# Row-maximum handling moved into the trip that computes the natural scores, with the transposed maxima in a shared PSUM bank

A Trainium2 kernel in raw Bass, reviewed for correctness before it was run.

## The reference

~~~python
import numpy as np
import jax
import jax.numpy as jnp
def _softmax(x, axis=-1):
    return jax.nn.softmax(x, axis=axis)
def _gelu(x):
    return jax.nn.gelu(x, approximate=True)
def _silu(x):
    return jax.nn.silu(x)
def _sigmoid(x):
    return jax.nn.sigmoid(x)
def _layernorm(x, axis=-1, eps=1e-05):
    m = jnp.mean(x, axis=axis, keepdims=True)
    v = jnp.var(x, axis=axis, keepdims=True)
    return (x - m) / jnp.sqrt(v + eps)
def _scatter_add(tgt, idx, src, axis=0):
    return tgt.at[idx].add(src)
def _segment_sum(src, seg, n):
    return jax.ops.segment_sum(src, seg, n)
kernel_name = 'mk_flamingo_gated_d1_seqx_r8_5c1ed3'
def setup_inputs(seed: int=0):
    np.random.seed(seed)
    _w = jnp.asarray
    def _rec_inputs():
        import jax
        import jax.numpy as jnp
        _rk = jax.random.key(seed)
        x = -0.0002928 + 1 * jax.random.normal(jax.random.fold_in(_rk, 1), (32, 128, 128), jnp.float32)
        _lenS = 128 - jax.random.randint(jax.random.fold_in(_rk, 7), (32,), 0, max(1, 128 // 4) + 1, jnp.int32)
        _lenS2 = 128 - jax.random.randint(jax.random.fold_in(_rk, 8), (32,), 0, max(1, 128 // 4) + 1, jnp.int32)
        _ctx_1024P = jax.random.normal(jax.random.fold_in(_rk, 11), (32, 16, 128), jnp.float32)
        _ctx_1024c = jax.random.dirichlet(jax.random.fold_in(_rk, 511), 0.3 * jnp.ones((16,), jnp.float32), (32, 128))
        _ctx_1024t = jnp.einsum('bsk,bkd->bsd', _ctx_1024c, _ctx_1024P)
        _ctx_1024t = _ctx_1024t * jax.lax.rsqrt(jnp.mean(jnp.square(_ctx_1024t)) + 1e-12) * 0.953939
        ctx_1024 = -1.39393e-06 + 0.999914 * (_ctx_1024t + 0.3 * jax.random.normal(jax.random.fold_in(_rk, 611), (32, 128, 128), jnp.float32))
        _validS = jnp.arange(128)[None, :] < _lenS[:, None]
        _validS2 = jnp.arange(128)[None, :] < _lenS2[:, None]
        _causal = jnp.tril(jnp.ones((128, 128), dtype=bool))
        mask_BxSxS2_bk1 = jnp.broadcast_to(_validS2[:, None, :], (32, 128, 128))
        _g = jax.random.normal(jax.random.fold_in(_rk, 9001), (2, 1), jnp.float32)
        _g = jnp.sign(_g) * jnp.maximum(jnp.abs(_g), 1.0) + (_g == 0) * 1.0
        g_xattn = _g[0]
        g_ffn = _g[1]
        return (x, ctx_1024, mask_BxSxS2_bk1, g_xattn, g_ffn)
    x, ctx_1024, mask_BxSxS2_bk1, g_xattn, g_ffn = _rec_inputs()
    def _L0_xattn_setup():
        import jax, jax.numpy as jnp
        import numpy as np
        B, S, D, H = (2, 256, 128, 16)
        HD = D // H
        def _split_heads(x):
            b, s, _ = x.shape
            return x.reshape(b, s, H, HD).transpose(0, 2, 1, 3)
        key = jax.random.key(seed)
        ks = jax.random.split(key, 12)
        scale = 1.0 / np.sqrt(D)
        inp = {'query': jax.random.normal(ks[0], (B, S, D), jnp.float32), 'key': jax.random.normal(ks[1], (B, S, D), jnp.float32), 'value': jax.random.normal(ks[2], (B, S, D), jnp.float32), 'mask': jnp.broadcast_to(jnp.triu(jnp.ones((S, S), jnp.bool_), k=1), (B, S, S)), 'Wq': jax.random.normal(ks[3], (D, D), jnp.float32) * scale, 'bq': jnp.zeros((D,), jnp.float32), 'Wk': jax.random.normal(ks[4], (D, D), jnp.float32) * scale, 'bk': jnp.zeros((D,), jnp.float32), 'Wv': jax.random.normal(ks[5], (D, D), jnp.float32) * scale, 'bv': jnp.zeros((D,), jnp.float32), 'Wo': jax.random.normal(ks[6], (D, D), jnp.float32) * scale, 'bo': jnp.zeros((D,), jnp.float32)}
        return inp
    _L0_xattn_all = _L0_xattn_setup()
    _L0_xattn_in = {k: v for k, v in _L0_xattn_all.items() if k in ('Wq', 'bq', 'Wk', 'bk', 'Wv', 'bv', 'Wo', 'bo')}
    del _L0_xattn_all
    def _L0_ffn_setup():
        import jax, jax.numpy as jnp
        import numpy as np
        MAX_THRESHOLD = 0.125
        key = jax.random.key(seed)
        ks = jax.random.split(key, 5)
        B, S, D, FF, E = (2, 256, 128, 512, 8)
        sd = 1.0 / np.sqrt(D)
        sf = 1.0 / np.sqrt(FF)
        return {'inputs': jax.random.normal(ks[0], (B, S, D), dtype=jnp.float32), 'Wg': jax.random.normal(ks[1], (D, E), dtype=jnp.float32) * sd, 'bg': jnp.zeros((E,), dtype=jnp.float32), 'Wt': jax.random.normal(ks[2], (D, 1), dtype=jnp.float32) * sd, 'bt': jnp.zeros((1,), dtype=jnp.float32), 'W1': jax.random.normal(ks[3], (E, D, FF), dtype=jnp.float32) * sd, 'b1': jnp.zeros((E, FF), dtype=jnp.float32), 'W2': jax.random.normal(ks[4], (E, FF, D), dtype=jnp.float32) * sf, 'b2': jnp.zeros((E, D), dtype=jnp.float32)}
    _L0_ffn_all = _L0_ffn_setup()
    _L0_ffn_in = {k: v for k, v in _L0_ffn_all.items() if k in ('Wg', 'bg', 'Wt', 'bt', 'W1', 'b1', 'W2', 'b2')}
    del _L0_ffn_all
    return {'x': x, 'ctx_1024': ctx_1024, 'mask_BxSxS2_bk1': mask_BxSxS2_bk1, 'g_xattn': g_xattn, 'g_ffn': g_ffn, 'L0_xattn_Wq': _L0_xattn_in['Wq'], 'L0_xattn_bq': _L0_xattn_in['bq'], 'L0_xattn_Wk': _L0_xattn_in['Wk'], 'L0_xattn_bk': _L0_xattn_in['bk'], 'L0_xattn_Wv': _L0_xattn_in['Wv'], 'L0_xattn_bv': _L0_xattn_in['bv'], 'L0_xattn_Wo': _L0_xattn_in['Wo'], 'L0_xattn_bo': _L0_xattn_in['bo'], 'L0_ffn_Wg': _L0_ffn_in['Wg'], 'L0_ffn_bg': _L0_ffn_in['bg'], 'L0_ffn_Wt': _L0_ffn_in['Wt'], 'L0_ffn_bt': _L0_ffn_in['bt'], 'L0_ffn_W1': _L0_ffn_in['W1'], 'L0_ffn_b1': _L0_ffn_in['b1'], 'L0_ffn_W2': _L0_ffn_in['W2'], 'L0_ffn_b2': _L0_ffn_in['b2']}
def reference(x, ctx_1024, mask_BxSxS2_bk1, g_xattn, g_ffn, L0_xattn_Wq, L0_xattn_bq, L0_xattn_Wk, L0_xattn_bk, L0_xattn_Wv, L0_xattn_bv, L0_xattn_Wo, L0_xattn_bo, L0_ffn_Wg, L0_ffn_bg, L0_ffn_Wt, L0_ffn_bt, L0_ffn_W1, L0_ffn_b1, L0_ffn_W2, L0_ffn_b2):
    import jax
    import jax.numpy as jnp
    def _L0_xattn_ref(query, key, value, mask, Wq, bq, Wk, bk, Wv, bv, Wo, bo):
        import jax, jax.numpy as jnp
        import numpy as np
        B, S, D, H = (2, 256, 128, 16)
        HD = D // H
        def _split_heads(x):
            b, s, _ = x.shape
            return x.reshape(b, s, H, HD).transpose(0, 2, 1, 3)
        q = _split_heads(query @ Wq.T + bq)
        k = _split_heads(key @ Wk.T + bk)
        v = _split_heads(value @ Wv.T + bv)
        scores = jnp.einsum('bhqd,bhkd->bhqk', q, k) / jnp.sqrt(jnp.float32(HD))
        scores = jnp.where(mask[:, None, :, :], jnp.finfo(scores.dtype).min, scores)
        attn = jax.nn.softmax(scores, axis=-1)
        ctx = jnp.einsum('bhqk,bhkd->bhqd', attn, v)
        merged = ctx.transpose(0, 2, 1, 3).reshape(query.shape[0], -1, D)
        out = merged @ Wo.T + bo
        return out
    def _L0_ffn_ref(inputs, Wg, bg, Wt, bt, W1, b1, W2, b2):
        import jax, jax.numpy as jnp
        import numpy as np
        MAX_THRESHOLD = 0.125
        x = inputs.reshape(-1, inputs.shape[-1])
        gate = jax.nn.softmax(x @ Wg + bg, axis=-1)
        thr = jax.nn.sigmoid(x @ Wt + bt) * MAX_THRESHOLD
        adapted = gate - thr
        mask = (adapted >= 0).astype(x.dtype)
        w = adapted * mask
        s = jnp.sum(w, axis=-1, keepdims=True)
        s = jnp.where(s == 0, jnp.ones_like(s), s)
        w = w / s
        h = jax.nn.gelu(jnp.einsum('td,edf->etf', x, W1) + b1[:, None, :])
        eo = jnp.einsum('etf,efd->etd', h, W2) + b2[:, None, :]
        out = jnp.einsum('te,etd->td', w, eo)
        return out.reshape(inputs.shape)
    x = x + jnp.tanh(g_xattn[0]) * _L0_xattn_ref(_layernorm(x, axis=-1), ctx_1024, ctx_1024, mask_BxSxS2_bk1, L0_xattn_Wq, L0_xattn_bq, L0_xattn_Wk, L0_xattn_bk, L0_xattn_Wv, L0_xattn_bv, L0_xattn_Wo, L0_xattn_bo)
    x = x + jnp.tanh(g_ffn[0]) * _L0_ffn_ref(_layernorm(x, axis=-1), L0_ffn_Wg, L0_ffn_bg, L0_ffn_Wt, L0_ffn_bt, L0_ffn_W1, L0_ffn_b1, L0_ffn_W2, L0_ffn_b2)
    return x
_drawn_inputs = setup_inputs
def setup_inputs(seed=0):
    import zlib
    import numpy as np
    out = dict(_drawn_inputs(seed))
    spreads = {'L0_xattn_bq': (0.0, 0.363),
     'L0_xattn_bk': (0.0, 0.8),
     'L0_xattn_bv': (0.0, 0.1),
     'L0_xattn_bo': (0.0, 0.1),
     'L0_ffn_bg': (0.0, 0.365),
     'L0_ffn_b1': (0.0, 0.1),
     'L0_ffn_b2': (0.0, 0.1)}
    factors = {}
    for name, (base, spread) in spreads.items():
        noise = np.random.default_rng([zlib.crc32(name.encode()), seed]).standard_normal(out[name].shape)
        drawn = base * np.exp(spread * noise) if base else spread * noise
        out[name] = jnp.asarray(drawn.astype(out[name].dtype))
    for name, factor in factors.items():
        out[name] = (out[name] * factor).astype(out[name].dtype)
    return out
~~~

## The kernel before

This version passed the check below.

Parts that the change does not touch are left out, as marked.

~~~python
from contextlib import ExitStack
import concourse.bass as bass
from concourse import mybir
F32 = mybir.dt.float32
F32R = mybir.dt.float32r
BF16 = mybir.dt.bfloat16
U8 = mybir.dt.uint8
I32 = mybir.dt.int32
ALU = mybir.AluOpType
ACT = mybir.ActivationFunctionType
AX = mybir.AxisListType
P = 128
B, S, D = 32, 128, 128
H, HD = 16, 8
E, FF = 8, 512
TOK = B * S
GB = 2
GT = GB * S
NG = B // GB
SLABS, ROWS = 4, 4
COMBOS = 4
FC = FF // P
CH = E * FC
BT = 512
NB = TOK // BT
TPB = BT // P
LAG = 4
HBUF = 8
NGATE = E + 1
EPS = 1e-5
SCALE = float(HD) ** -0.5
MASKED = -(2.0 ** 126)
MAX_THRESHOLD = 0.125
NW = 2 * E
BANKS = [["merged", "p23", "x2T", "gate"],
         ["p01", "p67", "heads"],
         ["inputs", "wo", "p45", "v"]]
OF_CUR = {"heads"}
OF_PRV = {"merged", "wo", "x2T", "gate"}
def bank_of(what):
    return [what in order for order in BANKS].index(True)
def fills(what, it):
    prv, cur, nxt = it
    order = BANKS[bank_of(what)]
# ... lines 45 to 58 left out
def gated_block(nc, a):
# ... lines 60 to 62 left out
    with ctx:
        def sb(name, shape, dt, stack=ctx):
            return stack.enter_context(nc.sbuf_tensor(name, shape, dt))
        def sem(name):
            return ctx.enter_context(nc.semaphore(name))
# ... lines 68 to 150 left out
        scores = psum_a.enter_context(nc.psum_tensor("scores", [P, 4, 512], F32))
        misc = psum_a.enter_context(nc.psum_tensor("misc", [P, 3, 512], F32))
        heads = psum_a.enter_context(nc.psum_tensor("heads", [P, GB, GT], F32))
        psum_a.close()
        psum_b = ExitStack()
        ps_h = psum_b.enter_context(nc.psum_tensor("ps_h", [P, 4, BT], F32))
        ps_w = psum_b.enter_context(nc.psum_tensor("ps_w", [P, BT], F32))
        ps_t = psum_b.enter_context(nc.psum_tensor("ps_t", [P, TPB, D], F32))
        ps_y = psum_b.enter_context(nc.psum_tensor("ps_y", [P, 2, BT], F32))
        psum_b.close()
        psum_g = ExitStack()
        ps_wT = psum_g.enter_context(nc.psum_tensor("ps_wT", [P, 4, 1024], BF16))
# ... lines 163 to 190 left out
        probs_done = [sem("probs0_done"), sem("probs1_done")]
        pv_done = [sem("pv0_done"), sem("pv1_done")]
        headsT_done = sem("headsT_done")
        km_in = sem("km_in")
        kcur_in = sem("kcur_in")
        qm_in = sem("qm_in")
        max_in = sem("max_in")
        maxhigh_done = sem("maxhigh_done")
        max_done = sem("max_done")
        max_full = sem("max_full")
        maxT_done = sem("maxT_done")
        recip_done = sem("recip_done")
        biased_done = sem("biased_done")
        x1_done = sem("x1_done")
        stats2_done = sem("stats2_done")
        aggr2_done = sem("aggr2_done")
        var2_done = sem("var2_done")
        rstd2_done = sem("rstd2_done")
        x2n_done = sem("x2n_done")
        x2T_done = sem("x2T_done")
# ... lines 211 to 235 left out
        N_WTS = 14 * 16
        def settle(eng):
            eng.sem_inc(waited, 1)
        def misc_wait_full(eng, what, it):
            k = bank_of(what)
            eng.wait_ge(misc_full[k], fills(what, it))
        def misc_wait_read(eng, what, it):
            k = bank_of(what)
            eng.wait_ge(misc_read[k], fills(what, it))
        def misc_wait_free(eng, what, it):
            k = bank_of(what)
            n = fills(what, it)
            if not (isinstance(n, int) and n == 1):
                eng.wait_ge(misc_read[k], n - 1)
        def last_heads(it):
            prv, cur, nxt = it
# ... lines 252 to 254 left out
        def wait_count(eng, s, n):
            if not (isinstance(n, int) and n <= 0):
                eng.wait_ge(s, n)
        def fill_of(group, b, s):
            return group * (GB * SLABS // 2) + (b * (SLABS // 2) + s // 2 + 1)
        def loop(eng, body):
# ... lines 261 to 277 left out
        def _(sp):
            ctx_v = a["ctx"].rearrange("(g b p) d -> g p b d", p=P, b=GB)
            mask_v = a["mask"].rearrange("(g b) q k -> g q b k", b=GB)
            sp.dma_start(x_all[:, 0:GB, :], a["x"][0:GB * S, :].rearrange("(b p) d -> p b d", p=P)).then_inc(x_in, 16)
            sp.dma_start(ident[:], a["ident"]).then_inc(wts_in, 16)
            sp.dma_start(ctx_sb[:], ctx_v[0]).then_inc(ctx_in, 16)
            sp.dma_start(mask_words[:], mask_v[0]).then_inc(mask_in, 16)
# ... lines 285 to 293 left out
            sp.dma_start(wg_sb[:], a["wg"]).then_inc(wts_in, 16)
            sp.dma_start(bg_row[:], a["bg"].partition_broadcast(P)).then_inc(wts_in, 16)
            sp.dma_start(b1_sb[:], a["b1"]).then_inc(wts_in, 16)
            sp.dma_start(b2_sb[:], a["b2"]).then_inc(wts_in, 16)
            sp.dma_start(w_raw[:], a["w_ffn"][0]).then_inc(w_in, 16)
            sp.dma_start(x_all[:, GB:, :], a["x"][GB * S:, :].rearrange("(b p) d -> p b d", p=P)).then_inc(x_rest_in, 16)
            def body(prv, cur, nxt):
                it = (prv, cur, nxt)
                if nxt is not None:
                    dyn = prv is not None and not isinstance(prv, int)
                    ahead = cur + 2 if dyn else nxt + 1
                    at = bass.ds(ahead, 1) if dyn else ahead
                    misc_wait_full(sp, "inputs", it)
                    settle(sp)
                    sp.dma_start(ctx_sb[:], ctx_v[at]).then_inc(ctx_in, 16)
                if cur is not None:
                    sp.wait_ge(maxT_done, cur + 1)
                    settle(sp)
                    for j in range(2):
                        sp.dma_start(q_masked[24 + j:25 + j, :, :, :].rearrange("p s r q -> p (s r) q").bitcast(F32),
                                     maxT[H * j:H * j + H, :].bitcast(F32)).then_inc(max_in, 16)
                if nxt is not None:
                    misc_wait_read(sp, "p01", it)
                    settle(sp)
                    misc_wait_read(sp, "p23", it)
                    settle(sp)
                    if cur is not None:
                        sp.wait_ge(scoresN_full[1], fill_of(cur, GB - 1, SLABS - 1))
                        settle(sp)
                    else:
                        sp.wait_ge(pad_done, 2)
                    for r in range(ROWS):
                        rows = slice(32 * r, 32 * r + 32)
                        sp.dma_start(k_masked[rows, :, r, :].bitcast(F32), k_stack[rows, :, :].bitcast(F32)).then_inc(km_in, 16)
                    sp.wait_ge(wsplit_done, nxt + 1)
                    settle(sp)
                    sp.dma_start(w_raw[:], a["w_ffn"][at]).then_inc(w_in, 16)
                    misc_wait_read(sp, "p45", it)
                    settle(sp)
                    misc_wait_read(sp, "p67", it)
                    settle(sp)
                    if cur is not None:
                        sp.wait_ge(scoresT_full[1], fill_of(cur, GB - 1, SLABS - 1))
                        settle(sp)
                    sp.dma_start(k_cur[:].bitcast(F32), k_stack[:].bitcast(F32)).then_inc(kcur_in, 16)
                    for r in range(ROWS):
                        rows = slice(32 * r, 32 * r + 24)
                        sp.dma_start(q_masked[rows, :, r, :].bitcast(F32), q_stack[rows, :, :].bitcast(F32)).then_inc(qm_in, 16)
                    sp.wait_ge(maskcur_done, nxt + 1)
                    settle(sp)
                    sp.dma_start(mask_words[:], mask_v[at]).then_inc(mask_in, 16)
            loop(sp, body)
            out_v = a["out"].rearrange("(g t p) d -> g p t d", p=P, t=TPB)
            with sp.Fori(0, NB) as g:
                sp.wait_ge(t_read, g + 1)
                settle(sp)
                sp.dma_start(out_v[g], y_out[:]).then_inc(y_stored, 16)
            sp.wait_ge(y_stored, 16 * NB)
        @block.gpsimd
        def _(pool):
            nc.gpsimd.memset(power[:], -0.5).then_inc(const_pool, 1)
# ... lines 355 to 359 left out
            for n, (lo, hi) in enumerate(((0, GB), (GB, B))):
                pool.wait_ge(ln1_aggr, hi)
                nc.gpsimd.tensor_scalar(rstd[:, lo:hi], mean_var[:, lo:hi, 1], EPS, 1.0, ALU.add, ALU.mult).then_inc(ln1_pool, 1)
                pool.wait_ge(ln1_pool, 4 * n + 1)
                nc.gpsimd.tensor_tensor(rstd[:, lo:hi], rstd[:, lo:hi], power[:, lo:hi], ALU.pow).then_inc(ln1_pool, 1)
                pool.wait_ge(ln1_pool, 4 * n + 2)
                nc.gpsimd.tensor_tensor(shift[:, lo:hi], mean_var[:, lo:hi, 0], rstd[:, lo:hi], ALU.mult).then_inc(ln1_pool, 1)
                pool.wait_ge(ln1_pool, 4 * n + 3)
                nc.gpsimd.tensor_scalar(shift[:, lo:hi], shift[:, lo:hi], -1.0, 0.0, ALU.mult, ALU.add).then_inc(ln1_pool, 1)
                pool.wait_ge(ln1_pool, 4 * n + 4)
                if n == 0:
                    for b in range(GB):
                        nc.gpsimd.tensor_scalar(xn[:, b, :], x_all[:, b, :], rstd[:, b:b + 1], shift[:, b:b + 1],
                                                ALU.mult, ALU.add).then_inc(xn_done, 1)
                    pool.wait_ge(wts_in, N_WTS)
                    pool.wait_ge(qk_w_done, 1)
                    nc.gpsimd.tensor_scalar(bo_row[:], bo_row[:], tanh_g[:, 0:1], 0.0, ALU.mult, ALU.add).then_inc(const_pool, 1)
            def body(prv, cur, nxt):
                if nxt is not None:
                    if cur is not None:
                        last = {None: (None, None, 0), 0: (None, 0, 1)}.get(prv if prv is None or isinstance(prv, int) else "x")
                        k = bank_of("inputs")
                        pool.wait_ge(misc_full[k], fills("inputs", last) if last else (cur - 1) * len(BANKS[k]) + fills("inputs", (0, 0, 0)))
                        settle(pool)
                        ts = bass.ds(cur * GB + GB, GB)
# ... lines 385 to 388 left out
                        nc.gpsimd.tensor_tensor(xn[:], xn[:], shift[:, ts].unsqueeze(2).to_broadcast([P, GB, D]),
                                                ALU.add).then_inc(xn_done, GB)
                if cur is not None:
                    if prv is not None:
                        misc_wait_read(pool, "wo", (prv, cur, nxt))
                        settle(pool)
                    nc.gpsimd.tensor_tensor(x_biased[:], x_all[:, bass.ds(cur * GB, GB), :],
# ... lines 396 to 431 left out
            def body_b(g):
                for e in range(1, E):
                    pool.wait_ge(weighted_done, g * E + (e + 1))
                    if e > 1:
                        pool.wait_ge(added, g * (E - 1) + (e - 1))
                    nc.gpsimd.tensor_tensor(yT[:], yT[:], weighted[:, e % 2, :], ALU.add).then_inc(added, 1)
            loop_b(pool, body_b)
        @block.scalar
        def _(act):
            act.wait_ge(wts_in, N_WTS)
            nc.scalar.activation(tanh_g[:], gates[:], ACT.Tanh).then_inc(qk_w_done, 1)
            nc.scalar.activation(wqk_high[:, SLABS * P:], wqk_raw[:, SLABS * P:], ACT.Copy).then_inc(qk_w_done, 1)
            nc.scalar.activation(wqk_high[:, 0:SLABS * P], wqk_raw[:, 0:SLABS * P], ACT.Copy).then_inc(qk_w_done, 1)
            nc.scalar.activation(wv_high[:], wv_raw, ACT.Copy).then_inc(qk_w_done, 1)
            nc.scalar.activation(ident_b[:], ident[:], ACT.Copy).then_inc(const_act, 1)
            nc.scalar.activation(masked_ident[:], ident[:], ACT.Copy, scale=MASKED).then_inc(const_act, 1)
            def exp_slab(cur, b, s):
                act.wait_ge(scoresT_full[s % 2], fill_of(cur, b, s))
                wait_count(act, pv_done[s // 2], cur * GB + b)
                nc.scalar.activation(probs[:, s // 2, (s % 2) * 4 * S:(s % 2 + 1) * 4 * S], scores[:, s % 2, :],
                                     ACT.Exp, scale=SCALE).then_inc(scoresT_read[s % 2], 1)
            def body(prv, cur, nxt):
                it = (prv, cur, nxt)
                def parts(i):
                    what = f"p{i}{i + 1}"
                    misc_wait_full(act, what, it)
                    if i >= SLABS:
                        misc_wait_read(act, f"p{i - 4}{i - 3}", it)
                    for k in range(2):
                        nc.scalar.activation(part[:, (i + k) % 4, :], misc[:, bank_of(what), k * GT:(k + 1) * GT], ACT.Identity,
                                             scale=low_rows[:, i + k:i + k + 1],
                                             bias=bqk_low[:, i + k:i + k + 1]).then_inc(part_done, 1)
                if nxt is not None:
                    misc_wait_full(act, "inputs", it)
                    nc.scalar.activation(inT_high[:], misc[:, bank_of("inputs"), :], ACT.Copy).then_inc(high_done, 1)
                if prv is not None:
                    misc_wait_full(act, "merged", it)
                    nc.scalar.activation(mergedT[:], misc[:, bank_of("merged"), 0:GT], ACT.Copy).then_inc(misc_read[0], 1)
                if nxt is not None:
                    if cur is None:
                        act.wait_ge(bias_low_done, 1)
                    parts(0)
                if cur is not None:
                    act.wait_ge(max_full, cur + 1)
                    wait_count(act, max_in, cur * 32)
                    nc.scalar.activation(maxT[:], heads[0:2 * H, 0, :], ACT.Copy).then_inc(maxT_done, 1)
                if nxt is not None:
                    parts(2)
                if nxt is not None:
                    parts(4)
                    parts(6)
                if cur is not None:
                    for b in range(GB):
                        for s in range(SLABS):
                            exp_slab(cur, b, s)
                if prv is not None:
                    misc_wait_full(act, "x2T", it)
                    wait_count(act, x2low_done, prv)
                    nc.scalar.activation(x2T[:], misc[:, bank_of("x2T"), 0:GT], ACT.Copy).then_inc(misc_read[0], 1)
                if prv is not None:
                    misc_wait_read(act, "x2T", it)
                    nc.scalar.activation(x2_high[:, bass.ds(prv * GT, GT)], x2T[:], ACT.Copy).then_inc(x2high_done, 1)
                if cur is not None:
                    act.wait_ge(pv_done[1], cur * GB + GB)
                    nc.scalar.activation(headsT[:], heads[:], ACT.Copy).then_inc(headsT_done, 1)
            loop(act, body)
            act.wait_ge(g_dve, 2)
            nc.scalar.activation(g_exp[:], g_exp[:], ACT.Exp).then_inc(g_act, 1)
            nc.scalar.activation(g_thr[:], logits[:, :, E], ACT.Exp, scale=-1.0).then_inc(g_act, 1)
            act.wait_ge(wT_zeroed, 1)
            for q in range(4):
                act.wait_ge(g_full, q + 1)
                nc.scalar.activation(expert_wT[0:3 * E, 1024 * q:1024 * (q + 1)], ps_wT[0:3 * E, q, :], ACT.Copy).then_inc(g_copied, 1)
            wait_spare_loads(act)
            def body_b(g):
                for j in range(CH):
                    e = j // FC
                    act.wait_ge(h_full, g * CH + (j + 1))
                    wait_count(act, low2_done, g * CH + (j - HBUF + 1))
                    nc.scalar.activation(h_sb[:, j % HBUF, :], ps_h[:, j % 4, :], ACT.Gelu_apprx_tanh,
                                         bias=b1_sb[:, j:j + 1]).then_inc(h_done, 1)
                    if j % FC == 2:
                        act.wait_ge(wrow_full, g * E + (e + 1))
                        wait_count(act, weighted_done, g * E + (e - 1))
                        nc.scalar.activation(w_row[:, e % 2, :], ps_w[:], ACT.Copy).then_inc(wrow_done, 1)
            loop_b(act, body_b)
        @block.vector
        def _(dve):
            def ln1(lo, hi):
                for t in range(lo, hi):
                    nc.vector.bn_stats(stats[:, t, :], x_all[:, t, :]).then_inc(ln1_stats, 1)
                for t in range(lo, hi):
                    dve.wait_ge(ln1_stats, t + 1)
                    nc.vector.bn_aggr(mean_var[:, t, :], stats[:, t, :]).then_inc(ln1_aggr, 1)
            nc.vector.memset(q_masked[:].bitcast(F32), 0.0).then_inc(pad_done, 1)
            nc.vector.memset(k_masked[:].bitcast(F32), 0.0).then_inc(pad_done, 1)
            dve.wait_ge(x_in, 16)
            ln1(0, GB)
            dve.wait_ge(wts_in, N_WTS)
            nc.vector.tensor_tensor(bqk_low[:], bqk[:], low_rows[:], ALU.mult).then_inc(bias_low_done, 1)
            dve.wait_ge(qk_w_done, 4)
            nc.vector.tensor_tensor(wqk_low[:], wqk_raw, wqk_high[:].bitcast(F32), ALU.subtract).then_inc(qk_w_done, 1)
            nc.vector.tensor_tensor(wv_low[:], wv_raw, wv_high[:].bitcast(F32), ALU.subtract).then_inc(qk_w_done, 1)
            def max_slab(group, b, s):
                dve.wait_ge(scoresN_full[s % 2], fill_of(group, b, s))
                nc.vector.tensor_reduce(neg_max[:, b, ROWS * s:ROWS * s + ROWS],
                                        scores[:, 2 + s % 2, :].rearrange("p (r k) -> p r k", k=S),
                                        AX.X, ALU.max, negate=True).then_inc(scoresN_read[s % 2], 1)
            def body(prv, cur, nxt):
                it = (prv, cur, nxt)
                def stacks(i):
                    k = bank_of(f"p{i}{i + 1}")
                    dve.wait_ge(part_done, nxt * (2 * SLABS) + (i + 2))
                    for j in (i, i + 1):
                        dst = (k_stack if j < SLABS else q_stack)[:, j % SLABS, :]
                        ins = nc.vector.scalar_tensor_tensor(dst, misc[:, k, (j - i) * GT:(j - i + 1) * GT], bqk[:, j:j + 1],
                                                             part[:, j % 4, :].bitcast(F32), ALU.add, ALU.subtract)
                    ins.then_inc(misc_read[k], 1)
                if nxt is not None:
                    dve.wait_ge(high_done, nxt + 1)
                    nc.vector.tensor_tensor(inT_low[:], misc[:, bank_of("inputs"), :], inT_high[:].bitcast(F32),
                                            ALU.subtract).then_inc(misc_read[2], 1)
                if cur is not None:
                    max_slab(cur, 1, 2)
                    max_slab(cur, 1, 3)
                    for u in range(2):
                        dve.wait_ge(scoresN_read[u], fill_of(cur, GB - 1, SLABS - 1))
                    nc.vector.tensor_copy(max_parts[:, :, 0:H], neg_max[:]).then_inc(maxhigh_done, 1)
                    dve.wait_ge(maxhigh_done, cur + 1)
                    nc.vector.tensor_tensor(max_parts[:, :, H:2 * H], neg_max[:], max_parts[:, :, 0:H].bitcast(F32), ALU.subtract).then_inc(max_done, 1)
                if nxt is not None:
                    wait_count(dve, km_in, nxt * (ROWS * 16))
                    wait_count(dve, kcur_in, nxt * 16)
                    wait_count(dve, qm_in, nxt * (ROWS * 16))
                    stacks(0)
                if prv is not None:
                    misc_wait_full(dve, "wo", it)
                    dve.wait_ge(biased_done, prv + 1)
                    nc.vector.scalar_tensor_tensor(x_all[:, bass.ds(prv * GB, GB), :].rearrange("p b d -> p (b d)"),
                                                   misc[:, bank_of("wo"), 0:GT], tanh_g[:, 0:1], x_biased[:].rearrange("p b d -> p (b d)"),
                                                   ALU.mult, ALU.add).then_inc(misc_read[2], 1)
                    misc_wait_read(dve, "wo", it)
                    settle(dve)
                    for b in range(GB):
                        nc.vector.bn_stats(stats2[:, b, :], x_all[:, bass.ds(prv * GB + b, 1), :].rearrange("p b d -> p (b d)")).then_inc(stats2_done, 1)
                if nxt is not None:
                    stacks(2)
# ... lines 579 to 582 left out
                if prv is not None:
                    for b in range(GB):
# ... lines 585 to 587 left out
                        nc.vector.tensor_scalar(x2n[:, b, :], x_all[:, t, :].rearrange("p b d -> p (b d)"),
                                                mean_var2[:, b, 0:1], rstd2[:, b:b + 1], ALU.subtract, ALU.mult).then_inc(x2n_done, 1)
                if nxt is not None:
                    stacks(6)
                    if cur is None:
                        dve.wait_ge(x_rest_in, 16)
                        ln1(GB, B)
                        dve.wait_ge(const_pool, 4)
                if nxt is not None:
                    for s in range(SLABS):
                        max_slab(nxt, 0, s)
                    misc_wait_full(dve, "v", it)
                    if cur is not None:
                        dve.wait_ge(pv_done[1], cur * GB + GB)
                    for b in range(GB):
                        dst = bass.AP(v_pad, b * H * 32, [[GB * H * 32, P], [64, H // 2], [48, 2], [1, HD]])
                        ins = nc.vector.tensor_tensor(dst, misc[:, bank_of("v"), b * D:(b + 1) * D].rearrange("p (h o d) -> p h o d", o=2, d=HD),
                                                      bv_row[:].rearrange("p (h o d) -> p h o d", o=2, d=HD), ALU.add)
                    ins.then_inc(misc_read[2], 1)
                    max_slab(nxt, 1, 0)
                    max_slab(nxt, 1, 1)
                if prv is not None:
                    misc_wait_full(dve, "gate", it)
                    nc.vector.tensor_tensor(logits[:, bass.ds(prv * GB, GB), :],
                                            misc[:, bank_of("gate"), 0:GB * NGATE].rearrange("p (b e) -> p b e", e=NGATE),
                                            bg_row[:].unsqueeze(1).to_broadcast([P, GB, NGATE]), ALU.add).then_inc(misc_read[0], 1)
                if cur is not None:
                    misc_wait_full(dve, "heads", it)
                    hv = misc[:, bank_of("heads"), :].rearrange("p (bh c) -> p bh c", c=16)
                    nc.vector.reciprocal(sums_r[:].unsqueeze(2), hv[:, :, 8:9]).then_inc(recip_done, 1)
                    dve.wait_ge(recip_done, cur + 1)
                    nc.vector.tensor_tensor(merged[:], hv[:, :, 0:HD], sums_r[:].unsqueeze(2).to_broadcast([P, GB * H, HD]),
                                            ALU.mult).then_inc(misc_read[1], 1)
            def second_norm_var(prv):
                for b in range(GB):
                    dve.wait_ge(stats2_done, prv * GB + (b + 1))
                    settle(dve)
                    nc.vector.bn_aggr(mean_var2[:, b, :], stats2[:, b, :]).then_inc(aggr2_done, 1)
                dve.wait_ge(aggr2_done, prv * GB + GB)
                nc.vector.tensor_scalar(rstd2[:], mean_var2[:, :, 1], EPS, None, ALU.add).then_inc(var2_done, 1)
            loop(dve, body)
            steps = [0]
            def step(ins):
                steps[0] += 1
                ins.then_inc(g_dve, 1)
                dve.wait_ge(g_dve, steps[0])
            wide = [P, B, E]
            V = nc.vector
            misc_wait_read(dve, "gate", (NG - 1, None, None))
            step(V.tensor_reduce(g_max[:], logits[:, :, 0:E], AX.X, ALU.max))
            step(V.tensor_tensor(g_exp[:], logits[:, :, 0:E], g_max[:].unsqueeze(2).to_broadcast(wide), ALU.subtract))
# ... lines 639 to 657 left out
            def finish(g):
                dve.wait_ge(t_full, g + 1)
                wait_count(dve, y_stored, g * 16)
                V.tensor_tensor(y_out[:], ps_t[:], x_all[:, bass.ds(g * TPB, TPB), :], ALU.add).then_inc(t_read, 1)
            def combine(g, e):
                dve.wait_ge(w2_done, g * CH + FC * (e + 1))
# ... lines 664 to 671 left out
                V.scalar_tensor_tensor(dst, ps_y[:, e % 2, :], b2_sb[:, e:e + 1], w_row[:, e % 2, :],
                                       ALU.add, ALU.mult).then_inc(weighted_done, 1)
            def body_b(g):
                def high(j):
# ... lines 676 to 678 left out
                def low(j):
                    dve.wait_ge(high2_done, g * CH + (j + 1))
                    V.tensor_tensor(h_low[:, j % HBUF, :], h_sb[:, j % HBUF, :], h_high[:, j % HBUF, :].bitcast(F32),
                                    ALU.subtract).then_inc(low2_done, 1)
                high(0)
                for j in range(CH):
# ... lines 685 to 691 left out
                for e in range((CH - LAG) // FC - 1, E):
                    combine(g, e)
            loop_b(dve, body_b)
            finish(NB - 1)
        @block.tensor
        def _(pe):
            mm = nc.tensor.matmul
            def body(prv, cur, nxt):
                it = (prv, cur, nxt)
                def turn(what, src, n=GB):
                    k = bank_of(what)
                    misc_wait_free(pe, what, it)
                    for b in range(n):
                        ins = nc.tensor.transpose(misc[:, k, b * S:(b + 1) * S], src(b), ident[:])
                    ins.then_inc(misc_full[k], 1)
                def project(i):
                    what = f"p{i}{i + 1}"
                    k = bank_of(what)
                    misc_wait_free(pe, what, it)
                    at = 0 if i < SLABS else GT
                    src_h, src_l = inT_high[:, at:at + GT], inT_low[:, at:at + GT]
                    for j in (i, i + 1):
                        at = (j + SLABS) % (2 * SLABS) * P
# ... lines 715 to 717 left out
                        mm(dst, wqk_high[:, cols], src_l, start=False, stop=False)
                        ins = mm(dst, wqk_low[:, cols], src_h, start=False, stop=True)
                    ins.then_inc(misc_full[k], 1)
                if nxt is not None:
                    pe.wait_ge(ctx_in, nxt * 16 + 16)
                    pe.wait_ge(xn_done, nxt * GB + GB)
                    turn("inputs", lambda b: ctx_sb[:, b, :] if b < GB else xn[:, b - GB, :], 2 * GB)
                    if cur is None:
                        pe.wait_ge(qk_w_done, 6)
                if cur is not None:
                    natural(cur, 1, 2)
                    natural(cur, 1, 3)
                if prv is not None:
                    pe.wait_ge(misc_read[1], last_heads(it))
                    turn("merged", lambda b: merged[:, b * H:(b + 1) * H, :].rearrange("p h d -> p (h d)"))
                if nxt is not None:
                    misc_wait_read(pe, "inputs", it)
                    project(0)
                if prv is not None:
                    misc_wait_read(pe, "merged", it)
                    misc_wait_free(pe, "wo", it)
                    for b in range(GB):
                        ins = mm(misc[:, bank_of("wo"), b * D:(b + 1) * D], mergedT[:, b * S:(b + 1) * S], wo_sb[:], start=True, stop=True)
                    ins.then_inc(misc_full[2], 1)
                if cur is not None:
                    pe.wait_ge(max_done, cur + 1)
                    wait_count(pe, headsT_done, cur)
                    for b in range(GB):
                        ins = nc.tensor.transpose(heads[0:2 * H, 0, b * S:(b + 1) * S], max_parts[:, b, :].bitcast(F32), ident[:])
                    ins.then_inc(max_full, 1)
                if nxt is not None:
                    project(2)
                    project(4)
                    project(6)
                if cur is not None:
                    pe.wait_ge(kcur_in, cur * 16 + 16)
                    pe.wait_ge(qm_in, cur * (ROWS * 16) + ROWS * 16)
                    pe.wait_ge(max_in, cur * 32 + 32)
                    pe.wait_ge(maskcur_done, cur + 1)
                    for s in range(SLABS):
# ... lines 758 to 766 left out
                if nxt is not None:
                    pe.wait_ge(km_in, nxt * (ROWS * 16) + ROWS * 16)
                    misc_wait_read(pe, "p45", it)
                    misc_wait_read(pe, "p67", it)
                    pe.wait_ge(masknxt_done, nxt + 1)
                    natural(nxt, 0, 0)
# ... lines 773 to 775 left out
                    natural(nxt, 0, 1)
                if cur is not None:
                    transposed(cur, 1, 3)
                if nxt is not None:
                    natural(nxt, 0, 2)
                if cur is not None:
                    values(cur, 1, 0)
                if nxt is not None:
                    natural(nxt, 0, 3)
                if prv is not None:
                    misc_wait_read(pe, "x2T", it)
                    misc_wait_free(pe, "gate", it)
                    for b in range(GB):
                        ins = mm(misc[:, bank_of("gate"), b * NGATE:(b + 1) * NGATE], x2T[:, b * S:(b + 1) * S], wg_sb[:], start=True, stop=True)
                    ins.then_inc(misc_full[0], 1)
                if nxt is not None:
                    misc_wait_free(pe, "v", it)
                    for b in range(GB):
                        dst = misc[:, bank_of("v"), b * D:(b + 1) * D]
                        h_, l_ = inT_high[:, b * S:(b + 1) * S], inT_low[:, b * S:(b + 1) * S]
                        mm(dst, h_, wv_high[:], start=True, stop=False)
                        mm(dst, l_, wv_high[:], start=False, stop=False)
                        ins = mm(dst, h_, wv_low[:], start=False, stop=True)
                    ins.then_inc(misc_full[2], 1)
                if cur is not None:
                    values(cur, 1, 1)
                if nxt is not None:
                    natural(nxt, 1, 0)
                    natural(nxt, 1, 1)
                if cur is not None:
                    misc_wait_free(pe, "heads", it)
                    pe.wait_ge(headsT_done, cur + 1)
                    for b in range(GB):
                        for k in range(2):
                            ins = nc.tensor.transpose(misc[:, bank_of("heads"), (2 * b + k) * P:(2 * b + k + 1) * P],
                                                      headsT[:, b, k * P:(k + 1) * P], ident[:])
                    ins.then_inc(misc_full[1], 1)
            def transposed(cur, b, s):
                wait_count(pe, scoresT_read[s % 2], fill_of(cur, b, s) - 1)
                dst = scores[:, s % 2, :].rearrange("p (r q) -> p r q", r=ROWS)
                mm(dst, k_cur[:, s, b * S:(b + 1) * S], q_masked[:, s, :, b * S:(b + 1) * S], start=True, stop=False)
                mm(dst, mask_cur[:, b, :], masked_ident[:].unsqueeze(1).to_broadcast([P, ROWS, P]),
                   start=False, stop=True).then_inc(scoresT_full[s % 2], 1)
            def natural(nxt, b, s):
                wait_count(pe, scoresN_read[s % 2], fill_of(nxt, b, s) - 1)
                dst = scores[:, 2 + s % 2, :].rearrange("p (r k) -> p r k", r=ROWS)
                mm(dst, q_stack[:, s, b * S:(b + 1) * S], k_masked[:, s, :, b * S:(b + 1) * S], start=True, stop=False)
                mm(dst, masked_ident[:], mask_nxt[:, b, :].unsqueeze(1).to_broadcast([P, ROWS, S]),
                   start=False, stop=True).then_inc(scoresN_full[s % 2], 1)
            def values(cur, b, k):
                for s in (2 * k, 2 * k + 1):
                    pe.wait_ge(scoresT_read[s % 2], fill_of(cur, b, s))
                if b == 0 and k == 0:
                    wait_count(pe, headsT_done, cur)
                for o in range(2):
                    for t in range(4):
                        hh = 2 * t + o
                        ins = mm(heads[32 * t:32 * t + 32, b, k * P:(k + 1) * P], v_pad[:, b, 8 * k + hh, :],
                                 probs[:, k, hh * S:(hh + 1) * S], start=(o == 0), stop=(o == 1))
                ins.then_inc(pv_done[k], 1)
            pe.wait_ge(wts_in, N_WTS)
            pe.wait_ge(const_act, 2)
            loop(pe, body)
            pe.wait_ge(g_dve, 20)
            for q in range(4):
                for k in range(8):
                    ins = nc.tensor.transpose(ps_wT[0:3 * E, q, k * P:(k + 1) * P], w_parts[:, 8 * q + k, :], ident_b[:])
                ins.then_inc(g_full, 1)
            pe.wait_ge(g_copied, 4)
            pe.wait_ge(sel_done, 1)
# ... lines 846 to 886 left out
def kernel(**inputs):
# ... lines 888 to 932 left out
    for name, arr in arrays.items():
        arr = np.ascontiguousarray(arr)
        feed[f"in_{name}"] = arr
        aps[name] = nc.dram_tensor(f"in_{name}", arr.shape, mybir.dt.from_np(arr.dtype), kind="ExternalInput").ap()
    aps["out"] = nc.dram_tensor("out_y", (TOK, D), F32, kind="ExternalOutput").ap()
# ... lines 938 to 941 left out
~~~

## The change

The change finishes all eight natural score slabs of a group, their row maxima and the high/low split of those maxima within the trip where the group is `nxt`. Previously the last two slabs and the split ran in the following trip. The transposed maxima become a fifth occupant, "max", of the first `misc` bank and stop borrowing `heads`, so the `max_full` and `maxT_done` semaphores go away. ACT copies the maxima out at the end of the trip and SP sends them into rows 24 and 25 of `q_masked`, so the next trip's transposed scores can start sooner. On the tensor engine, the value projection is interleaved with the remaining natural slabs.

~~~diff
--- before.py
+++ after.py
@@ -31,9 +31,9 @@
 SCALE = float(HD) ** -0.5
 MASKED = -(2.0 ** 126)
 MAX_THRESHOLD = 0.125
 NW = 2 * E
-BANKS = [["merged", "p23", "x2T", "gate"],
+BANKS = [["merged", "p23", "x2T", "gate", "max"],
          ["p01", "p67", "heads"],
          ["inputs", "wo", "p45", "v"]]
 OF_CUR = {"heads"}
 OF_PRV = {"merged", "wo", "x2T", "gate"}
@@ -196,10 +196,8 @@
         qm_in = sem("qm_in")
         max_in = sem("max_in")
         maxhigh_done = sem("maxhigh_done")
         max_done = sem("max_done")
-        max_full = sem("max_full")
-        maxT_done = sem("maxT_done")
         recip_done = sem("recip_done")
         biased_done = sem("biased_done")
         x1_done = sem("x1_done")
         stats2_done = sem("stats2_done")
@@ -305,14 +303,8 @@
                     at = bass.ds(ahead, 1) if dyn else ahead
                     misc_wait_full(sp, "inputs", it)
                     settle(sp)
                     sp.dma_start(ctx_sb[:], ctx_v[at]).then_inc(ctx_in, 16)
-                if cur is not None:
-                    sp.wait_ge(maxT_done, cur + 1)
-                    settle(sp)
-                    for j in range(2):
-                        sp.dma_start(q_masked[24 + j:25 + j, :, :, :].rearrange("p s r q -> p (s r) q").bitcast(F32),
-                                     maxT[H * j:H * j + H, :].bitcast(F32)).then_inc(max_in, 16)
                 if nxt is not None:
                     misc_wait_read(sp, "p01", it)
                     settle(sp)
                     misc_wait_read(sp, "p23", it)
@@ -341,8 +333,13 @@
                         sp.dma_start(q_masked[rows, :, r, :].bitcast(F32), q_stack[rows, :, :].bitcast(F32)).then_inc(qm_in, 16)
                     sp.wait_ge(maskcur_done, nxt + 1)
                     settle(sp)
                     sp.dma_start(mask_words[:], mask_v[at]).then_inc(mask_in, 16)
+                    misc_wait_read(sp, "max", it)
+                    settle(sp)
+                    for j in range(2):
+                        sp.dma_start(q_masked[24 + j:25 + j, :, :, :].rearrange("p s r q -> p (s r) q").bitcast(F32),
+                                     maxT[H * j:H * j + H, :].bitcast(F32)).then_inc(max_in, 16)
             loop(sp, body)
             out_v = a["out"].rearrange("(g t p) d -> g p t d", p=P, t=TPB)
             with sp.Fori(0, NB) as g:
                 sp.wait_ge(t_read, g + 1)
@@ -470,12 +467,8 @@
                 if nxt is not None:
                     if cur is None:
                         act.wait_ge(bias_low_done, 1)
                     parts(0)
-                if cur is not None:
-                    act.wait_ge(max_full, cur + 1)
-                    wait_count(act, max_in, cur * 32)
-                    nc.scalar.activation(maxT[:], heads[0:2 * H, 0, :], ACT.Copy).then_inc(maxT_done, 1)
                 if nxt is not None:
                     parts(2)
                 if nxt is not None:
                     parts(4)
@@ -493,8 +486,12 @@
                     nc.scalar.activation(x2_high[:, bass.ds(prv * GT, GT)], x2T[:], ACT.Copy).then_inc(x2high_done, 1)
                 if cur is not None:
                     act.wait_ge(pv_done[1], cur * GB + GB)
                     nc.scalar.activation(headsT[:], heads[:], ACT.Copy).then_inc(headsT_done, 1)
+                if nxt is not None:
+                    misc_wait_full(act, "max", it)
+                    wait_count(act, max_in, nxt * 32)
+                    nc.scalar.activation(maxT[:], misc[0:2 * H, bank_of("max"), 0:GT], ACT.Copy).then_inc(misc_read[0], 1)
             loop(act, body)
             act.wait_ge(g_dve, 2)
             nc.scalar.activation(g_exp[:], g_exp[:], ACT.Exp).then_inc(g_act, 1)
             nc.scalar.activation(g_thr[:], logits[:, :, E], ACT.Exp, scale=-1.0).then_inc(g_act, 1)
@@ -550,16 +547,8 @@
                 if nxt is not None:
                     dve.wait_ge(high_done, nxt + 1)
                     nc.vector.tensor_tensor(inT_low[:], misc[:, bank_of("inputs"), :], inT_high[:].bitcast(F32),
                                             ALU.subtract).then_inc(misc_read[2], 1)
-                if cur is not None:
-                    max_slab(cur, 1, 2)
-                    max_slab(cur, 1, 3)
-                    for u in range(2):
-                        dve.wait_ge(scoresN_read[u], fill_of(cur, GB - 1, SLABS - 1))
-                    nc.vector.tensor_copy(max_parts[:, :, 0:H], neg_max[:]).then_inc(maxhigh_done, 1)
-                    dve.wait_ge(maxhigh_done, cur + 1)
-                    nc.vector.tensor_tensor(max_parts[:, :, H:2 * H], neg_max[:], max_parts[:, :, 0:H].bitcast(F32), ALU.subtract).then_inc(max_done, 1)
                 if nxt is not None:
                     wait_count(dve, km_in, nxt * (ROWS * 16))
                     wait_count(dve, kcur_in, nxt * 16)
                     wait_count(dve, qm_in, nxt * (ROWS * 16))
@@ -593,25 +582,30 @@
                         dve.wait_ge(x_rest_in, 16)
                         ln1(GB, B)
                         dve.wait_ge(const_pool, 4)
                 if nxt is not None:
-                    for s in range(SLABS):
-                        max_slab(nxt, 0, s)
+                    for b in range(GB):
+                        for s in range(SLABS):
+                            max_slab(nxt, b, s)
+                if prv is not None:
+                    misc_wait_full(dve, "gate", it)
+                    nc.vector.tensor_tensor(logits[:, bass.ds(prv * GB, GB), :],
+                                            misc[:, bank_of("gate"), 0:GB * NGATE].rearrange("p (b e) -> p b e", e=NGATE),
+                                            bg_row[:].unsqueeze(1).to_broadcast([P, GB, NGATE]), ALU.add).then_inc(misc_read[0], 1)
+                if nxt is not None:
+                    for u in range(2):
+                        dve.wait_ge(scoresN_read[u], fill_of(nxt, GB - 1, SLABS - 1))
+                    nc.vector.tensor_copy(max_parts[:, :, 0:H], neg_max[:]).then_inc(maxhigh_done, 1)
+                    dve.wait_ge(maxhigh_done, nxt + 1)
+                    nc.vector.tensor_tensor(max_parts[:, :, H:2 * H], neg_max[:], max_parts[:, :, 0:H].bitcast(F32), ALU.subtract).then_inc(max_done, 1)
                     misc_wait_full(dve, "v", it)
                     if cur is not None:
                         dve.wait_ge(pv_done[1], cur * GB + GB)
                     for b in range(GB):
                         dst = bass.AP(v_pad, b * H * 32, [[GB * H * 32, P], [64, H // 2], [48, 2], [1, HD]])
                         ins = nc.vector.tensor_tensor(dst, misc[:, bank_of("v"), b * D:(b + 1) * D].rearrange("p (h o d) -> p h o d", o=2, d=HD),
                                                       bv_row[:].rearrange("p (h o d) -> p h o d", o=2, d=HD), ALU.add)
                     ins.then_inc(misc_read[2], 1)
-                    max_slab(nxt, 1, 0)
-                    max_slab(nxt, 1, 1)
-                if prv is not None:
-                    misc_wait_full(dve, "gate", it)
-                    nc.vector.tensor_tensor(logits[:, bass.ds(prv * GB, GB), :],
-                                            misc[:, bank_of("gate"), 0:GB * NGATE].rearrange("p (b e) -> p b e", e=NGATE),
-                                            bg_row[:].unsqueeze(1).to_broadcast([P, GB, NGATE]), ALU.add).then_inc(misc_read[0], 1)
                 if cur is not None:
                     misc_wait_full(dve, "heads", it)
                     hv = misc[:, bank_of("heads"), :].rearrange("p (bh c) -> p bh c", c=16)
                     nc.vector.reciprocal(sums_r[:].unsqueeze(2), hv[:, :, 8:9]).then_inc(recip_done, 1)
@@ -697,13 +691,13 @@
         def _(pe):
             mm = nc.tensor.matmul
             def body(prv, cur, nxt):
                 it = (prv, cur, nxt)
-                def turn(what, src, n=GB):
+                def turn(what, src, n=GB, rows=P):
                     k = bank_of(what)
                     misc_wait_free(pe, what, it)
                     for b in range(n):
-                        ins = nc.tensor.transpose(misc[:, k, b * S:(b + 1) * S], src(b), ident[:])
+                        ins = nc.tensor.transpose(misc[0:rows, k, b * S:(b + 1) * S], src(b), ident[:])
                     ins.then_inc(misc_full[k], 1)
                 def project(i):
                     what = f"p{i}{i + 1}"
                     k = bank_of(what)
@@ -723,11 +717,8 @@
                     pe.wait_ge(xn_done, nxt * GB + GB)
                     turn("inputs", lambda b: ctx_sb[:, b, :] if b < GB else xn[:, b - GB, :], 2 * GB)
                     if cur is None:
                         pe.wait_ge(qk_w_done, 6)
-                if cur is not None:
-                    natural(cur, 1, 2)
-                    natural(cur, 1, 3)
                 if prv is not None:
                     pe.wait_ge(misc_read[1], last_heads(it))
                     turn("merged", lambda b: merged[:, b * H:(b + 1) * H, :].rearrange("p h d -> p (h d)"))
                 if nxt is not None:
@@ -738,14 +729,8 @@
                     misc_wait_free(pe, "wo", it)
                     for b in range(GB):
                         ins = mm(misc[:, bank_of("wo"), b * D:(b + 1) * D], mergedT[:, b * S:(b + 1) * S], wo_sb[:], start=True, stop=True)
                     ins.then_inc(misc_full[2], 1)
-                if cur is not None:
-                    pe.wait_ge(max_done, cur + 1)
-                    wait_count(pe, headsT_done, cur)
-                    for b in range(GB):
-                        ins = nc.tensor.transpose(heads[0:2 * H, 0, b * S:(b + 1) * S], max_parts[:, b, :].bitcast(F32), ident[:])
-                    ins.then_inc(max_full, 1)
                 if nxt is not None:
                     project(2)
                     project(4)
                     project(6)
@@ -781,8 +766,9 @@
                 if cur is not None:
                     values(cur, 1, 0)
                 if nxt is not None:
                     natural(nxt, 0, 3)
+                    natural(nxt, 1, 0)
                 if prv is not None:
                     misc_wait_read(pe, "x2T", it)
                     misc_wait_free(pe, "gate", it)
                     for b in range(GB):
@@ -796,13 +782,25 @@
                         mm(dst, h_, wv_high[:], start=True, stop=False)
                         mm(dst, l_, wv_high[:], start=False, stop=False)
                         ins = mm(dst, h_, wv_low[:], start=False, stop=True)
                     ins.then_inc(misc_full[2], 1)
+                if nxt is not None:
+                    natural(nxt, 1, 1)
+                    natural(nxt, 1, 2)
+                    misc_wait_free(pe, "v", it)
+                    for b in range(GB):
+                        dst = misc[:, bank_of("v"), b * D:(b + 1) * D]
+                        h_, l_ = inT_high[:, b * S:(b + 1) * S], inT_low[:, b * S:(b + 1) * S]
+                        mm(dst, h_, wv_high[:], start=True, stop=False)
+                        mm(dst, l_, wv_high[:], start=False, stop=False)
+                        ins = mm(dst, h_, wv_low[:], start=False, stop=True)
+                    ins.then_inc(misc_full[2], 1)
+                    natural(nxt, 1, 3)
                 if cur is not None:
                     values(cur, 1, 1)
                 if nxt is not None:
-                    natural(nxt, 1, 0)
-                    natural(nxt, 1, 1)
+                    pe.wait_ge(max_done, nxt + 1)
+                    turn("max", lambda b: max_parts[:, b, :].bitcast(F32), GB, 2 * H)
                 if cur is not None:
                     misc_wait_free(pe, "heads", it)
                     pe.wait_ge(headsT_done, cur + 1)
                     for b in range(GB):
~~~

## The check

The check is the build for the chip, then a run in the instruction-level simulator with its race detector on. The run must end, and the outputs must be finite and agree with the reference within bounds. The ways it can end:

A. it passes
B. a data race: two accesses to the same memory (SBUF, PSUM or DRAM) that nothing orders, a PSUM bank conflict among them
C. a semaphore race: a wait that different increments can meet, or an increment or clear that is not ordered with a wait and can change what the wait sees
D. deadlock or hang: instructions wait on each other for ever, whether the build finds the cycle, the simulator stops, or the run times out
E. NaN or inf turns up in an output or on the way
F. wrong values: finite, but they differ from the reference by more than the check allows
G. a read of memory that was never written or still holds another tile's data, or an access out of bounds
H. the build refuses the kernel: no space, an operand or instruction that the hardware rules do not allow, or a check of the builder such as low-precision accumulation
I. the chip stops the program with an error

## The review, before the run

**Least trusted place: the "v" fill of `misc` bank 2 on the tensor engine.** The hunk at 796 keeps the old value projection as context, ending in `ins.then_inc(misc_full[2], 1)`. It then adds a second complete copy after `natural(nxt, 1, 2)`, with its own `misc_wait_free(pe, "v", it)` and its own `ins.then_inc(misc_full[2], 1)`. No line removes the first copy. `BANKS[2]` still lists "v" once, and DVE still increments `misc_read[2]` once for it.

Counts for bank 2 (`fills` is partly hidden; numbers follow `BANKS` and `OF_PRV`):
- Trip (None, None, 0): inputs is 1, p45 is 2, v is 3. PE actually increments four times, so `misc_full[2]` ends at 4 and `misc_read[2]` at 3.
- Trip (None, 0, 1): inputs is fill 4. Every `misc_wait_full(..., "inputs", it)` waits for 4, which the duplicate v already supplied.
- Each later trip with a `nxt` adds one more to the excess.

**Inside trip 0 the duplicate is harmless.** The second `misc_wait_free` repeats the first condition and passes. Both writes are on PE, in order, with identical values. DVE reads v only after `max_slab(nxt, 1, 3)`, whose `scoresN_full` comes from a matmul issued after both copies.

**Trip 1 loses its ordering.**
- ACT finishes the max copy, passes `misc_wait_full(act, "inputs", it)` at once, and reads all 512 columns of bank 2 into `inT_high`. PE's `turn("inputs", ...)` writes that bank after waiting, as to the bank's reads, only for `misc_read[2] >= 3` (DVE's v read). Nothing orders the ACT read with those transposes.
- The same ACT read is also unordered with DVE's v read of that bank. The Trainium skill's PSUM page says two engines on one bank and quadrant collide, even read against read.
- SP passes the same wait after its max DMAs and starts `sp.dma_start(ctx_sb[:], ctx_v[at])` for group 2. PE's transposes of group 1 from `ctx_sb` may not have run.
- Pool's guard before rewriting `xn` uses the same count and weakens from trip 2.

Finite wrong values would follow too (`inT_high` taken from v and the stale p45 projection), but the unordered access is already present. Only PE increments `misc_full[2]`, in program order, so no wait there has ambiguous increments. Extra increments only release waits early, so this is not a hang.

**Checked and found safe:**
- `scoresN`: natural slabs run (0,0) to (1,3) in order on PE, and `max_slab` consumes in the same order with `fill_of` unchanged.
- `q_stack` and `k_masked`: the previous group's natural slabs all end in the previous trip. SP still waits for `scoresN_full[1]` at `fill_of(cur, GB - 1, SLABS - 1)`.
- Bank 0: "max" is filled once and read once per `nxt`; gate is read by DVE before `max_done`, so `turn("max", ...)` can proceed.
- `max_parts`: DVE's rewrite next trip follows natural slabs that PE issues after the previous max transpose.
- `maxT`: ACT waits for `max_in` at `nxt * 32`; SP reads after `misc_wait_read(sp, "max", it)`.
- `q_masked` rows 24 and 25: written after the `scoresT_full[1]` wait; PE waits for `max_in` at `cur * 32 + 32`.
- Deadlock: the order natural slabs, `values(cur, 1, 1)`, max transpose, heads transpose has no cycle with DVE's maxima, gate, split, v, or with ACT's `headsT` then max.
- Shapes: `misc[0:32, k, 128 columns]` takes the transpose of a 128 by 32 source. Bank 2 was fully written by the first inputs, so the early read is stale but initialised.

Chances: A 3%, B 86%, C 4%, D 2%, E 1%, F 3%, G 0.5%, H 0.5%, I 0%.

Forecast: B

## The result

The version failed with a data race.

~~~text
PsumBankConflict: PSUM bank conflict (core 0): Activation READ(misc) and the earlier PE WRITE(misc) both use PSUM bank 6, partitions 0-31, and nothing orders them: the earlier instruction is PE instruction #62 and engine Activation is only synchronized with PE instructions through #58. Two engines may not access one 2048-byte PSUM bank within the same 32-partition quadrant at the same time, reads included and whether or not their bytes overlap (here partitions 0-127 on PE and 0-127 on Activation): the bank is one single-ported RAM per partition and the hardware does not arbitrate. On trn2 the NEFF runs to completion and NRT reports TRAINIUM_NC_ERROR_TYPE_PSUM_COLLISION (NRT_EXEC_COMPLETED_WITH_ERR, code 1004), a colliding read can return corrupted data and a colliding Activation or DVE write is mostly dropped; measured for every pairing of a PE write, an Activation read or write and a DVE read or write in one block, clean across quadrants and across banks. Order the two with a semaphore wait, or put them on different banks. (neuron-cc's scheduler fences such pairs, in a pass concourse does not run; Tile serializes the accesses to each PSUM bank.)
Prior Instruction I-2594 :  PE Matmult out=[dt.float32@misc_set+1408:[[1536, 128], [1, 128]]] in=[dt.float32@ident_sb_set:[[128, 128], [1, 128]], dt.float32@xn_set+128:[[256, 128], [1, 128]]] start_tensor_calc=True stop_tensor_calc=True is_transpose=True tile_size=(128, 128) tile_position=(0, 0)  update:S[misc2_full]++1
Current Instruction I-594 : ACT Activation wait:S[misc2_full]>=4 out=[dt.float32r@inT_high_set:[[512, 128], [1, 512]]] in=[dt.float32@misc_set+1024:[[1536, 128], [1, 512]], 0, 1, 0] func=ActivationFunctionType.Copy  update:S[high_done]++1
~~~

## The repair

A later version passed the same check. Against the failing version:

~~~diff
--- before.py
+++ after.py
@@ -769,27 +769,18 @@
                     natural(nxt, 0, 3)
                     natural(nxt, 1, 0)
                 if prv is not None:
                     misc_wait_read(pe, "x2T", it)
                     misc_wait_free(pe, "gate", it)
                     for b in range(GB):
                         ins = mm(misc[:, bank_of("gate"), b * NGATE:(b + 1) * NGATE], x2T[:, b * S:(b + 1) * S], wg_sb[:], start=True, stop=True)
                     ins.then_inc(misc_full[0], 1)
                 if nxt is not None:
-                    misc_wait_free(pe, "v", it)
-                    for b in range(GB):
-                        dst = misc[:, bank_of("v"), b * D:(b + 1) * D]
-                        h_, l_ = inT_high[:, b * S:(b + 1) * S], inT_low[:, b * S:(b + 1) * S]
-                        mm(dst, h_, wv_high[:], start=True, stop=False)
-                        mm(dst, l_, wv_high[:], start=False, stop=False)
-                        ins = mm(dst, h_, wv_low[:], start=False, stop=True)
-                    ins.then_inc(misc_full[2], 1)
-                if nxt is not None:
                     natural(nxt, 1, 1)
                     natural(nxt, 1, 2)
                     misc_wait_free(pe, "v", it)
                     for b in range(GB):
                         dst = misc[:, bank_of("v"), b * D:(b + 1) * D]
                         h_, l_ = inT_high[:, b * S:(b + 1) * S], inT_low[:, b * S:(b + 1) * S]
                         mm(dst, h_, wv_high[:], start=True, stop=False)
                         mm(dst, l_, wv_high[:], start=False, stop=False)
                         ins = mm(dst, h_, wv_low[:], start=False, stop=True)
~~~

## Why

**The fault.** The change inserts a value projection between `natural(nxt, 1, 2)` and `natural(nxt, 1, 3)`, and the old one above it stays. PE therefore fills "v" twice per trip that has a `nxt`, each time ending in `ins.then_inc(misc_full[2], 1)`. `BANKS` still reads `["inputs", "wo", "p45", "v"]`, so the waits on bank 2 computed from `fills` count one "v" per such trip.

**The arithmetic for bank 2.** "wo" needs a `prv`, so the first trip, (None, None, 0), should raise `misc2_full` three times: inputs, p45, v. With the duplicate it reaches 4. In the next trip, (None, 0, 1), "inputs" is fill 4. This is the `wait:S[misc2_full]>=4` printed on the ACT instruction.

**The instruction numbers agree.** PE's matmuls and transposes in the first trip can be counted if each projected row takes three matmuls; one of the three stands in left-out lines.
- Inputs take 4, the four `project` calls 24, and the first five `natural` calls 10, which makes 38.
- The first v takes 6, giving 44.
- `natural(nxt, 1, 1)` and `natural(nxt, 1, 2)` take 4, giving 48.
- The second v takes 6, giving 54. It makes the fourth increment.
- `natural(nxt, 1, 3)` takes 2, giving 56.
- The max transposes take 2, giving 58.

The next trip's four input transposes are then #59 to #62. The last of them is the tool's I-2594, which reads `xn_set+128` and carries `update:S[misc2_full]++1`.

ACT had already waited for "max", so it is "only synchronized with PE instructions through #58". Its wait for 4 is met by the increment at #54 and adds nothing. Before it refills the bank PE waits for its operands (`ctx_in`, `xn_done`) and for the DVE reads counted in `misc_read[2]`, the last of them that of v; none of these waits covers ACT's read. So ACT's 512-column read into `inT_high` and the transposes into the same bank are unordered. With four banks for `scores` and three for `misc`, bank 6 is `misc` index 2.

**Other waits on the same count.** The excess grows by one in each later trip with a `nxt`, so other waits on `misc_full[2]` open early too. SP's wait before it reloads `ctx_sb` is one. ACT's waits for "p45" and DVE's for "wo" and "v" are others. The run stopped at the first report, so these are read from the code, not run.

**The repair.** It deletes the first copy: its `misc_wait_free`, its loop and its increment. The only other deleted line is the `if nxt is not None:` that separated the copy from the following naturals. Nothing in the repair is unrelated.

One "v" fill again matches one entry in `BANKS` and one `misc_read[2]` increment from DVE. The fourth increment of `misc2_full` now comes from the last input transpose, so ACT's wait orders its read after PE's write. This cures the cause and does not merely quiet the checker, and the later version passed the same check.

**What is not settled.** No run shows which wrong values would have followed, or whether the other weakened waits would have been reported. Deleting the second copy and keeping the first would restore the same counts, but it was not run.

## On a chip

Yes, it can do harm. The Trainium skill's PSUM page says the hardware does not arbitrate between two engines on one bank and quadrant at the same time: when they collide, the run completes with status 1004 and colliding reads can return wrong data. By the code alone, an ACT read that runs ahead of the transposes would also load stale bank contents into `inT_high`.

## The review in hindsight

The review was right. The deciding step was comparing what the new hunk adds with what it removes: "No line removes the first copy." It then counted increments against the table: "`misc_full[2]` ends at 4 and `misc_read[2]` at 3", with the next trip's inputs as fill 4. That predicted the exact wait value, the ACT reader and the PE transposes of the report.

It also separated the letters soundly. Only PE raises `misc_full[2]`, in program order, which rules out ambiguous increments, and a surplus increment releases waits instead of blocking them.

Its further claims, such as the unordered DVE read of v and the early `ctx_sb` load, follow from the printed lines, but the run stopped before showing any of them.

## What to carry to other kernels

When a change moves a producer, check that the old site is gone: a leftover copy that writes identical values can be harmless in its own trip and still raise its semaphore once too often. Count the increments of each counting semaphore over one whole trip against the table from which the waits are computed, then see which wait of the next trip the surplus already satisfies. Where the waits are of the `wait_ge` kind, a surplus increment blocks none of them. It can let a consumer pass before its producer has run, and on a shared PSUM bank that can be a collision between two engines.
